# A change to a kernel

A Trainium2 kernel in raw Bass. Each change is traced through the code before it is run; then its result is given, and at the end why.

## The inputs

The reference program's inputs, by name, type and shape:

~~~text
x: float32 [1, 1024, 128]
ctx_1024: float32 [1, 6404, 128]
g_xattn: float32 [1]
g_ffn: float32 [1]
L0_xattn_Wq: float32 [128, 128]
L0_xattn_Wkv: float32 [16, 128]
L0_xattn_Wc: float32 [128, 128]
L0_ffn_rW1: float32 [128, 512]
L0_ffn_rb1: float32 [512]
L0_ffn_rW2: float32 [512, 512]
L0_ffn_rb2: float32 [512]
L0_ffn_rW3: float32 [512, 8]
L0_ffn_rb3: float32 [8]
L0_ffn_eW1: float32 [8, 128, 512]
L0_ffn_eb1: float32 [8, 512]
L0_ffn_eW2: float32 [8, 512, 128]
L0_ffn_eb2: float32 [8, 128]
~~~

## The kernel

This version passes the check below. Parts that the changes do not touch are left out, as marked.

~~~python
from contextlib import ExitStack
import concourse.bass as bass
from concourse import mybir
F32 = mybir.dt.float32
F32R = mybir.dt.float32r
BF16 = mybir.dt.bfloat16
U32 = mybir.dt.uint32
ALU = mybir.AluOpType
ACT = mybir.ActivationFunctionType
AX = mybir.AxisListType
P = 128
D = 128
TOK = 1024
NT = TOK // P
# ... lines 15 to 18 left out
H, DH = 16, 8
HALF = 512
# ... lines 21 to 24 left out
KH = HID // P
E, TOPK = 8, 2
CAP = int(TOK / E * 1.25)
SLOTS = E * CAP
NS = SLOTS // P
NG, GH = 4, 4
RS = 32
W = 256
NQ = TOK // W
TQ = W // P
HB = HALF // W
NCH = 8
CH_ENDS = [2 * -(-PAIRS * (c + 1) // (2 * NCH)) for c in range(NCH)]
CHUNKS = [(0 if c == 0 else CH_ENDS[c - 1], CH_ENDS[c]) for c in range(NCH)]
CHUNK = max(e - b for b, e in CHUNKS)
MID = CHUNKS[NCH // 2][0]
NKG = -(-PAIRS // HALF)
LOWEST = -3.0e38
LEAD = 5
FAR = 16384.0
def program(nc, x, ctx_mem, g_xattn, g_ffn, Wq, Wkv, Wc, rW1, rb1, rW2, rb2, rW3, rb3, eW1, eb1, eW2, eb2, out):
# ... lines 46 to 49 left out
    with ExitStack() as stack:
        def sb(name, shape, dt=F32):
            return stack.enter_context(nc.sbuf_tensor(name, shape, dt))
        def sem(name):
            return stack.enter_context(nc.semaphore(name))
        ps = stack.enter_context(nc.psum_tensor("ps", [P, 8 * HALF], F32))
        def bank(b, n=1):
            return ps[:, b * HALF:(b + n) * HALF]
        ident = sb("ident", [P, P])
# ... lines 59 to 62 left out
        C_WQ, C_WC, C_WKV, C_B, C_ROW = 0, 128, 256, 272, 320
# ... lines 64 to 82 left out
        attention = ExitStack()
        def sba(name, shape, dt=F32):
            return attention.enter_context(nc.sbuf_tensor(name, shape, dt))
        kv_nat = sba("kv_nat", [P, NKV, 2, D])
# ... lines 87 to 89 left out
        wq_nat = sba("wq_nat", [P, D])
        wkv_nat = sba("wkv_nat", [2 * DH, D])
        wc_nat = sba("wc_nat", [P, D])
        bias_nat = sba("bias_nat", [E * KH + 2 * KH + E, P])
# ... lines 94 to 108 stand in the diff
        best = sba("best", [P, 2, 2, 8])
        best8 = sba("best8", [P, 2, 2, 8])
        at8 = sba("at8", [P, 2, 2, 8], U32)
        later = sba("later", [P, 1])
        apart = sba("apart", [P, 1])
        at = sba("at", [P, 2], U32)
        pair = sba("pair", [P, 2, 2 * D])
# ... lines 116 to 121 left out
        own = sba("own", [P, P])
# ... lines 123 to 129 left out
        all_b = sba("all_b", [P, P], BF16)
# ... lines 131 to 144 left out
        k_a = sba("k_a", [P, 2, P], F32R)
# ... lines 146 to 149 left out
        k_low = sba("k_low", [P, 1])
# ... lines 151 to 153 left out
        mx = sba("mx", [P, NT, H])
        nm_hi = shared[0:H, 0:TOK]
        nm_lo = shared[0:H, TOK:2 * TOK]
        kd_a = shared[:, 2 * TOK:2 * TOK + HALF]
        kv_flat = kv_nat[:].rearrange("p t two d -> p (t two d)")
        m_all = (kv_flat[:, 0:PAIRS], kv_flat[:, PAIRS:2 * PAIRS])
        probs = kv_flat[:, 0:8 * W].rearrange("p (a j l) -> p a j l", a=2, j=GH)
# ... lines 161 to 164 left out
        rise = kv_flat[:, 16 * W:16 * W + 4 * HALF].rearrange("p (b k) -> p b k", b=4)
# ... lines 166 to 173 left out
        with ExitStack() as hidden:
            h1 = hidden.enter_context(nc.sbuf_tensor("h1", [P, KH, TOK], F32))
            h2 = hidden.enter_context(nc.sbuf_tensor("h2", [P, KH, TOK], F32))
# ... lines 177 to 188 left out
        place = sb("place", [P, TOPK * NT])
# ... lines 190 to 214 left out
        xn_rows = nc.dram_tensor("xn_rows", [TOK, D], F32)
        eo = sb("eo", [P, NS, 2, D], F32R)
        acc = sb("acc", [P, NT, D])
        fin = sb("fin", [P, NT, D])
        s_x = [sem(f"x_loaded{half}") for half in range(NL)]; s_kv = [sem(f"kv_loaded{j}") for j in range(6)]
        s_small = sem("small_loaded"); s_wql = sem("wq_loaded"); s_w = sem("weights_loaded")
        s_const = sem("pool_consts");
        s_cT = sem("consts_transposed"); s_cs = sem("consts_copied")
        s_ve = sem("variance_ready"); s_rstd = sem("rstd_ready"); s_xn = sem("xn_ready")
# ... lines 224 to 237 stand in the diff
        s_avT = sem("av_transposed"); s_att = sem("att_ready"); s_attT = sem("att_transposed"); s_attTs = sem("attT_copied")
        s_wc = sem("projected"); s_x1 = sem("x1_ready")
        s_dve = sem("dve_step"); s_dveb = sem("dve_attention_step"); s_pool = sem("pool_step")
        s_h1 = sem("h1_products"); s_h1s = sem("h1_ready"); s_h2 = sem("h2_products"); s_h2s = sem("h2_ready")
        s_r = sem("router_logits"); s_m8 = sem("router_sorted"); s_e8 = sem("router_exp")
        s_mask = sem("mask_ready"); s_pos = sem("positions_ready"); s_tok = sem("token_numbers_ready")
        s_xst = sem("xn_rows_stored"); s_pb = sem("place_picks_ready"); s_iw = sem("info_weights_ready"); s_pw = sem("weight_picks_ready"); s_inw = sem("info_weights_product"); s_in = sem("info_product")
        s_tokr = sem("slot_rows_ready"); s_rt = [sem(f"routed_gathered{t}") for t in range(NS)]
        s_dT = sem("routed_transposed"); s_dTs = sem("dT_copied")
        s_e1 = sem("expert_hidden_products"); s_e1s = sem("expert_hidden_ready")
        s_e2 = sem("expert_out_products"); s_e2s = sem("expert_out_ready")
        s_eT = sem("expert_out_turned"); s_eh = sem("expert_rows_rounded"); s_eo = sem("expert_rows_ready")
        s_cmb = sem("combined"); s_acc = sem("rows_added"); s_fin = sem("out_rows_ready"); s_out = sem("out_stored")
# ... lines 251 to 261 left out
        combine_at = lambda i: ((0, 1, 2, 7)[i // 2] * HALF + (i % 2) * 2 * D)
# ... lines 263 to 265 left out
        def max_jobs(T):
            units = H // (2 if T <= 4 else 1)
            jobs = []
            for i in range(NT):
                jobs += [(i, u) for u in range(units)]
                if i:
                    jobs.insert(len(jobs) - units + 1, (i - 1, None))
            return jobs + [(NT - 1, None)]
# ... lines 274 to 280 stand in the diff
            hu = 2 if T <= 4 else 1
            g, j = divmod(unit * hu, GH)
# ... lines 283 to 293 stand in the diff
            with eng.register("rows_" + str(eng.engine).split(".")[-1]) as reg:
                eng.wait_ge(s_count, 1)
                eng.reg_load(reg, n_rows[0:1, 0:1])
                n = eng.snap(reg, min_val=1, max_val=TOK)
# ... lines 298 to 305 left out
        def _(sp):
# ... lines 307 to 320 left out
            def minus_max_rows(T):
                for q, done in enumerate(max_turns(T)):
                    sp.wait_ge(s_p1u, done)
# ... lines 324 to 338 left out
        def _(pool):
# ... lines 340 to 356 left out
            for j in range(6):
                pool.wait_ge(s_kv[j], 16)
                r, tiles = (P, slice(j * KV_PIECE, (j + 1) * KV_PIECE)) if j < 5 else (TAIL, slice(NKV - 1, NKV))
                pool.tensor_tensor(kv_nat[0:r, tiles, 1, :], kv_nat[0:r, tiles, 1, :], kv_nat[0:r, tiles, 0, :],
                                   ALU.subtract).then_inc(s_kd, 1)
# ... lines 362 to 377 left out
            link(pool.tensor_tensor(k_low[:], ge[:, 5:6], ge[:, 6:7], ALU.subtract))
            link(pool.tensor_tensor(k_one[:], ge[:, 6:7], ge[:, 7:8], ALU.subtract))
            link(pool.tensor_scalar(q_sgn[:], q_low[:], -2.0, 1.0, ALU.mult, ALU.add))
            link(pool.tensor_scalar(k_sgn[:], k_low[:], -2.0, 1.0, ALU.mult, ALU.add))
            link(pool.memset(wq_rep[:], 0.0))
            pool.memset(wk_rep[:], 0.0).then_inc(s_const, 1)
            link(pool.memset(all_b[:], 1.0))
            link(pool.tensor_copy(below_b[:], below[:]))
            link(pool.memset(first[:], 0.0))
# ... lines 387 to 393 stand in the diff
                pool.tensor_tensor(q_rows[:, g, half * HALF:(half + 1) * HALF], q_x[:], q_a[:].bitcast(F32), ALU.add
                                   ).then_inc(s_q4u, 1)
            def index_of(i):
                link(pool.tensor_copy(at_f[:], at[:, i % 2:i % 2 + 1]))
                pool.wait_ge(s_dot, i + 1)
                link(pool.tensor_scalar(odd[:], dot[:, i % 2:i % 2 + 1], 0.0, None, ALU.is_gt))
                link(pool.tensor_scalar(idxf[:, i:i + 1], at_f[:], 2.0, odd[:, 0:1], ALU.mult, ALU.add))
                if i:
                    pool.wait_ge(s_row, i)
                pool.tensor_scalar(diag[:], ident[:], idxf[:, i:i + 1], None, ALU.mult).then_inc(s_diag, 1)
            def own_row(i):
# ... lines 405 to 407 left out
                pool.tensor_tensor(own[:], id_row[:, i * P:(i + 1) * P], not_earlier[:], ALU.add).then_inc(s_own, 1)
# ... lines 409 to 415 left out
            for i in range(NT):
# ... lines 417 to 428 left out
                pool.indirect_dma_start(out=pair[:, b2, :], out_offset=None, in_=kv_pairs,
                                        in_offset=bass.IndirectOffsetOnAxis(ap=at[:, b2:b2 + 1], axis=0)
                                        ).then_inc(s_pair[b2], 16)
# ... lines 432 to 434 left out
                pool.wait_ge(s_pair[b2], 16 * (i // 2 + 1))
                link(pool.tensor_tensor(pair[:, b2, D:], pair[:, b2, D:], pair[:, b2, 0:D], ALU.subtract))
                pool.wait_ge(s_qn, i // 4 + 1)
                pool.tensor_tensor(pair[:, b2, 0:D], pair[:, b2, D:], q_nat[:, i, :], ALU.mult).then_inc(s_dots, 1)
            first_of(NT - 2)
            def gather(T):
                pool.wait_ge(s_idxc, 1)
                for t in range(T):
                    if t >= 4:
                        pool.wait_ge(s_mT, t - 3)
# ... lines 445 to 452 stand in the diff
                t = slice(4 * half, 4 * half + 4)
                pool.tensor_tensor(rstd[:, t], var_eps[:, t], minus_half[:, t], ALU.pow).then_inc(s_rstd, 1)
            pool.wait_ge(s_x1, NT)
            link(pool.iota(tok1_i8[:], pattern=[[P, NT]], base=1, channel_multiplier=1))
# ... lines 457 to 459 left out
            for k in range(TOPK):
                link(pool.tensor_scalar(tile_of[:, k * NT:(k + 1) * NT], tok1[:], tok1[:, 0:1], 1.0 / P,
                                        ALU.subtract, ALU.mult))
# ... lines 463 to 473 left out
        def _(act):
# ... lines 475 to 519 left out
            for i in range(NT):
# ... lines 521 to 537 left out
                if i == 0:
# ... lines 539 to 547 left out
                    act.copy(wq_rep[:, :, 0:3 * DH].rearrange("p h (r d) -> p h r d", r=3),
                             consts[:, C_WQ:C_WQ + D].rearrange("p (h d) -> p h d", h=H).unsqueeze(2)
                             .broadcast_to([P, H, 3, DH])).then_inc(s_cs, 1)
            side_jobs(NT)
            index_row(NT - 1)
            def hidden_rows(layer, half, k):
                src, done, to, c = ((s_h1, s_h1s, h1, C_B + E * KH) if layer == 1 else
# ... lines 555 to 557 left out
                act.activation(to[:, k, half * HALF:(half + 1) * HALF], bank(n % 4), ACT.Relu,
                               bias=consts[:, c + k:c + k + 1]).then_inc(done, 1)
            def attention_act(T):
                for t in range(T + 1):
# ... lines 562 to 564 left out
                    if t:
                        act.wait_ge(s_mkv, t)
                        if t >= 3:
                            act.wait_ge(s_kb, t - 2)
                        b = 2 + (t - 1) % 2
                        act.activation(k_a[:, (t - 1) % 2, :], ps[:, b * HALF:b * HALF + P], ACT.Identity,
                                       scale=k_sgn[:, 0:1], bias=k_one[:, 0:1]).then_inc(s_ka, 1)
                act.wait_ge(s_kdp, 1)
                act.activation(kd_a[:, 0:T * P // 2], ps[:, 0:T * P // 2], ACT.Identity, scale=k_sgn[:, 0:1]
                               ).then_inc(s_kda, 1)
# ... lines 575 to 584 stand in the diff
                    q, g = divmod(group, NG)
                    act.wait_ge(s_avd, (group + 1) * T)
                    if q >= 2:
                        act.wait_ge(s_avT, TQ * (q - 1))
                    act.copy(av[:, q % 2, g, :], ps[:, 6 * HALF:6 * HALF + W]).then_inc(s_avc, 1)
                for period in range(1, NQ + 2):
                    for s in range(steps):
                        if period == NQ + 1 and s - 1 in HIDDEN_AT and s != 3:
                            for layer, k in HIDDEN_AT[s - 1]:
                                hidden_rows(layer, 0, k)
                        if period >= 2 and s >= 3 and (s - 3) % 4 == 0 and (s - 3) // 4 < TQ:
                            act.wait_ge(s_attT, TQ * (period - 2) + (s - 3) // 4 + 1)
                            act.copy(attT[:], ps[:, 7 * HALF:7 * HALF + P]).then_inc(s_attTs, 1)
                        take = jobs_at(T, (period - 1) * steps + s) if period <= NQ else ()
                        for m in take[:1]:
                            rise_of(m)
                        if period <= NQ:
                            u = (period - 1) * steps + s
                            if u >= 2:
# ... lines 604 to 610 stand in the diff
                            rise_of(m)
                        u = (period - 1) * steps + s
                        if u and s % T == 0 and u // T <= NQ * NG:
                            copy_av(u // T - 1)
                        if period == NQ + 1 and s == 0:
                            act.wait_ge(s_xT, NL + 1)
                            act.copy(xnT[:, 0:HALF], bank(4)).then_inc(s_xTs, 1)
                        if period == NQ + 1 and s == 3:
# ... lines 619 to 623 left out
            act.copy(xnT[:, HALF:], bank(5)).then_inc(s_xTs, 1)
# ... lines 625 to 629 left out
            act.activation(e8[:], below_top[:], ACT.Exp).then_inc(s_e8, 1)
            for e in range(E + 2):
# ... lines 632 to 642 left out
                if e >= 2 and e - 2 in groups:
                    act.wait_ge(s_iw, 1)
                    act.wait_ge(s_eT, groups.index(e - 2) + 1)
                    for n, t in enumerate(done_with[e - 2]):
                        act.activation(eo[:, t, 0, :], ps[:, 6 * HALF + n * P:6 * HALF + (n + 1) * P], ACT.Identity,
                                       scale=info[:, 1, t:t + 1]).then_inc(s_eh, 1)
        @block.vector
        def _(dve):
# ... lines 651 to 693 left out
            def hits_of(i):
# ... lines 695 to 701 left out
                dve.tensor_scalar(junk[:, 0:P], own[:], idxf[:, i:i + 1], 0.0, ALU.is_equal, ALU.add,
                                  accum_out=hits_b[:, i:i + 1]).then_inc(s_hits, 1)
# ... lines 704 to 755 left out
            link(dve.tensor_scalar(junk[:, 0:P], own[:], idxf[:, i:i + 1], 0.0, ALU.is_equal, ALU.add,
                                   accum_out=hits_b[:, i:i + 1]))
# ... lines 758 to 778 left out
            for i in range(NT):
                dve.tensor_scalar(pick_p[:, i, :], iota1[:], slot_p[:, i:i + 1], None, ALU.is_equal).then_inc(s_pk, 1)
# ... lines 781 to 783 left out
            dve.tensor_scalar(pad[:], row_c[:, 2, :], -1.0, 1.0, ALU.mult, ALU.add).then_inc(s_dve, 1)
# ... lines 785 to 789 left out
            def attention_dve(T):
# ... lines 791 to 795 left out
                for t in range(T):
                    n[0] += 1
                    if t:
                        dve.wait_ge(s_dveb, n[0] - 1)
                    dve.tensor_scalar(junk[:], id_row[:], row_f[:, t:t + 1], 0.0, ALU.is_equal, ALU.add,
# ... lines 801 to 807 stand in the diff
                        dve.wait_ge(s_mTs, T)
                        dve.tensor_tensor(memT_d[:, 0:hk], memT[:, hk:2 * hk], memT[:, 0:hk], ALU.subtract
# ... lines 810 to 855 stand in the diff
                for m in jobs_at(T, -1):
                    max_job(m)
                for period in range(1, NQ + 2):
                    for s in range(steps):
                        if period >= 2 and s >= 2 and s % 2 == 0 and (s - 2) // 4 < TQ:
                            i = TQ * (period - 2) + (s - 2) // 4
                            if (s - 2) % 4 == 0:
                                dve.wait_ge(s_avT, i + 1)
                                a = bank(7).rearrange("p (h d) -> p h d", h=H)
                                link(dve.reciprocal(rden[:], a[:, :, DH]))
                                dve.tensor_tensor(att[:].rearrange("p (h d) -> p h d", h=H), a[:, :, 0:DH],
                                                  rden[:].unsqueeze(2).broadcast_to([P, H, DH]), ALU.mult
                                                  ).then_inc(s_att, 1)
                            else:
                                dve.wait_ge(s_wc, i + 1)
                                dve.scalar_tensor_tensor(out=x1[:, i, :], in0=ps[:, 7 * HALF:7 * HALF + D],
                                                         scalar=gates[:, 0:1], in1=x_sb[:, i, :],
                                                         op0=ALU.mult, op1=ALU.add).then_inc(s_x1, 1)
# ... lines 874 to 959 left out
            for k in range(3):
                last = dve.tensor_tensor(pick_w[:, :, k, :], pick_a[:],
# ... lines 962 to 999 left out
        def _(pe):
# ... lines 1001 to 1004 left out
            def turn_kv(jobs):
                for k in jobs:
# ... lines 1007 to 1009 left out
                    for t in range(4 * g, min(4 * g + 4, NKV)):
                        pe.wait_ge(s_kd, t // KV_PIECE + 1)
                        r = P if t < NKV - 1 else TAIL
                        col = (6 + part) * HALF + (t - 4 * g) * P
                        last = pe.transpose(ps[:, col:col + r], kv_nat[0:r, t, part, :], ident[0:r, 0:r])
                    last.then_inc(s_kvT, 1)
            def turn_x(half):
                pe.wait_ge(s_xn, 4 * (half + 1))
                for t in range(4):
                    last = pe.transpose(ps[:, q_bank[half] * HALF + t * P:q_bank[half] * HALF + (t + 1) * P],
                                        xn[:, 4 * half + t, :], ident[:])
                last.then_inc(s_xT, 1)
# ... lines 1022 to 1025 left out
            def project_q_nat(half):
                pe.wait_ge(s_qlo, half + 1)
                for t in range(4):
                    last = pe.matmul(ps[:, 6 * HALF + t * P:6 * HALF + (t + 1) * P],
                                     xnT[:, half * HALF + t * P:half * HALF + (t + 1) * P], consts[:, C_WQ:C_WQ + D],
                                     start=True, stop=True)
                last.then_inc(s_qnp, 1)
# ... lines 1033 to 1039 left out
            def small_operands():
                pe.wait_ge(s_const, 2)
                pe.wait_ge(s_small, 16 * 9)
                pe.wait_ge(s_klo, 2 * NKG)
                pe.transpose(ps[:, b7 + C_WC:b7 + C_WC + D], wc_nat[:], ident[:])
                pe.transpose(ps[:, b7 + C_WKV:b7 + C_WKV + 2 * DH], wkv_nat[:], ident[0:2 * DH, 0:2 * DH])
                nb = E * KH + 2 * KH + E
# ... lines 1047 to 1055 stand in the diff
                    pe.wait_ge(s_rowc, i)
                else:
                    pe.wait_ge(s_qn, NL)
                pe.matmul(ps[:, 6 * HALF:6 * HALF + P], ones[:], diag[:], start=True, stop=True).then_inc(s_row, 1)
# ... lines 1060 to 1068 left out
            for i in range(NT):
                q_h, q_l = q_hi[:, i * P:(i + 1) * P], q_lo[:, i * P:(i + 1) * P]
                for c, (start, end) in enumerate(CHUNKS):
# ... lines 1072 to 1078 left out
                    if m >= 3:
                        pe.wait_ge(s_scu, m - 2)
                    for part, done in ((1, s_scd), (0, s_sc)):
# ... lines 1082 to 1086 left out
                        pe.matmul(o, q_l, hi, start=False, stop=True).then_inc(done, 1)
                    if c == 2 and i >= 1:
                        side_jobs(i)
                    if i == 1 and c == 0:
                        pe.wait_ge(s_qn, 1)
# ... lines 1092 to 1096 left out
                if i == 0:
                    pe.wait_ge(s_klo, 2 * NKG)
                    project_q_nat(0)
                    small_operands()
# ... lines 1101 to 1109 stand in the diff
            pe.matmul(sl, below_b[:], first[:], start=True, stop=False)
            pe.matmul(sl, all_b[:], seen_f[:], start=False, stop=True).then_inc(s_slot, 1)
            keep_clock(3, 8, all_b)
            for i in range(NT):
                pe.wait_ge(s_pk, i + 1)
                last = pe.matmul(ps[:, 5 * HALF:5 * HALF + 3 * NT], pick_p[:, i, :],
                                 pick_t[:, i].rearrange("p k t -> p (k t)"), start=(i == 0), stop=(i == NT - 1))
            last.then_inc(s_rows, 1)
            keep_clock(3, 10, all_b)
            def hidden_products(layer, half, k):
# ... lines 1120 to 1128 left out
                for c in range(KH):
                    last = pe.matmul(bank(n % 4), rw2_sb[:, c, k * P:(k + 1) * P], h1[:, c, cols],
                                     start=(c == 0), stop=(c == KH - 1))
                last.then_inc(s_h2, 1)
            def turn_xn(half):
                pe.wait_ge(s_xn, NT + 4 * (half + 1))
                for t in range(4):
                    last = pe.transpose(ps[:, (4 + half) * HALF + t * P:(4 + half) * HALF + (t + 1) * P],
                                        xn[:, 4 * half + t, :], ident[:])
                last.then_inc(s_xT, 1)
            def attention_pe(T):
                for t in range(T + 1):
# ... lines 1141 to 1145 left out
                    if t:
                        k = t - 1
                        pe.wait_ge(s_mTs, t)
                        if k >= 2:
                            pe.wait_ge(s_kb, k - 1)
# ... lines 1151 to 1158 left out
                hk = T * P // 2
                pe.wait_ge(s_md, 1)
                pe.matmul(ps[:, 0:hk], wk_rep[:].rearrange("p j r -> p (j r)"), memT_d[:, 0:hk], start=True, stop=True
                          ).then_inc(s_kdp, 1)
                keep_clock(6, 7, all_b)
                pe.wait_ge(s_kb, T)
                pe.wait_ge(s_kdb, 1)
                pe.wait_ge(s_q4u, NT)
                jobs, steps, n = max_jobs(T), NG * T, 0
                hu = 2 if T <= 4 else 1
                def weigh(u):
                    group, t = divmod(u, T)
                    pe.wait_ge(s_ex, (GH // HB) * (u + 1))
                    if t == 0 and group:
                        pe.wait_ge(s_avc, group)
                    for j in range(GH):
                        last = pe.matmul(ps[RS * j:RS * (j + 1), 6 * HALF:6 * HALF + W], v_ext[:, t, :],
# ... lines 1176 to 1208 stand in the diff
                    for s in range(steps):
                        take = jobs_at(T, (period - 1) * steps + s) if period <= NQ else ()
                        for m in take[:1]:
                            max_job(m)
                        if period <= NQ:
                            q = period - 1
                            g, t = divmod(s, T)
# ... lines 1216 to 1229 stand in the diff
                            max_job(m)
                        u = (period - 1) * steps + s
                        if 1 <= u <= NQ * steps:
                            weigh(u - 1)
# ... lines 1234 to 1240 stand in the diff
                            i = TQ * (period - 2) + (s - 1) // 4
                            part = (s - 1) % 4
                            if part == 0:
                                pe.wait_ge(s_avc, NG * (period - 1))
                                if i:
                                    pe.wait_ge(s_x1, i)
                                for g in range(NG):
                                    last = pe.transpose(ps[:, b7 + g * P:b7 + (g + 1) * P],
                                                        av[:, period % 2, g, (i % TQ) * P:(i % TQ + 1) * P], ident[:])
                                last.then_inc(s_avT, 1)
                            elif part == 1:
                                pe.wait_ge(s_att, i + 1)
                                pe.transpose(ps[:, b7:b7 + P], att[:], ident[:]).then_inc(s_attT, 1)
# ... lines 1254 to 1266 left out
            def router_products(tiles):
                for i in tiles:
                    pe.wait_ge(s_h2s, KH * (i // 4 + 1))
                    for c in range(KH):
                        o = (6 + i // 4) * HALF + (i % 4) * E
                        last = pe.matmul(ps[:, o:o + E], h2[:, c, i * P:(i + 1) * P],
# ... lines 1273 to 1286 left out
            for i in range(TOPK * NT):
                pe.wait_ge(s_pb, i + 1)
                last = pe.matmul(ps[:, 5 * HALF:5 * HALF + 2 * NS], pick_b[:, i, :],
# ... lines 1290 to 1293 left out
            def slot_free(item):
                if item >= 2:
                    before = item - 2
# ... lines 1297 to 1310 left out
            for e in range(E + 3):
                if e == 1:
                    pe.wait_ge(s_pw, 1)
                    for i in range(TOPK * NT):
                        last = pe.matmul(ps[:, 6 * HALF:6 * HALF + 3 * NS], pick_b[:, i, :],
                                         pick_w[:, i].rearrange("p k s -> p (k s)"), start=(i == 0), stop=(i == TOPK * NT - 1))
                    last.then_inc(s_inw, 1)
                for k in range(KH):
# ... lines 1319 to 1324 left out
                    if 1 <= e <= E:
# ... lines 1326 to 1328 left out
                        last = pe.matmul(ps[:, 5 * HALF:5 * HALF + CAP], ew2_sb[:, e - 1, k, :], hh[:, (e - 1) % 2, k, :],
# ... lines 1330 to 1336 left out
                if e >= 2 and e - 2 in groups:
# ... lines 1338 to 1342 left out
                    for n, t in enumerate(done_with[e - 2]):
                        last = pe.transpose(ps[:, 6 * HALF + n * P:6 * HALF + (n + 1) * P], eoT[:, t * P:(t + 1) * P], ident[:])
                    last.then_inc(s_eT, 1)
                if e >= 3 and e - 3 in groups:
                    pe.wait_ge(s_eo, rows_done)
                    for t in done_with[e - 3]:
                        for i in range(NT):
                            c = combine_at(i)
                            last = pe.matmul(ps[:, c:c + 2 * D], get[:, t, i * P:(i + 1) * P],
# ... lines 1352 to 1372 left out
~~~

## The check

Each version is built for the chip and then run in the instruction-level simulator with its race detector on. The run must end, and the outputs must be finite and agree with the reference within bounds. A version can fail by a data race, a semaphore race, a deadlock, NaN or inf, wrong values, a read of memory that it has not written, or a refusal by the build. The simulator fills memory that was never written with NaN and refuses most reads of bytes that still belong to an earlier tile.

## Change 1, to the kernel above

~~~diff
--- before.py
+++ after.py
@@ -94,15 +94,14 @@
         row10 = sba("row10", [1, E + 2])
         wq_rep = sba("wq_rep", [P, H, RS])
         wk_rep = sba("wk_rep", [P, GH, RS])
-        kd_blk = sba("kd_blk", [P, GH, HALF], F32R)
+        kd_rows = sba("kd_rows", [P, HALF], F32R)
         q_rows = sba("q_rows", [P, NG, TOK], F32R)
-        with ExitStack() as early:
-            gain = early.enter_context(nc.sbuf_tensor("gain", [P, 3, CHUNK], F32))
-            q_nat = early.enter_context(nc.sbuf_tensor("q_nat", [P, NT, D], F32))
-            q_a = early.enter_context(nc.sbuf_tensor("q_a", [P, HALF], F32R))
-            pick_p = early.enter_context(nc.sbuf_tensor("pick_p", [P, NT, P], BF16))
-            q_x = early.enter_context(nc.sbuf_tensor("q_x", [P, HALF], F32))
-        k_blk = sba("k_blk", [P, GH, TOK], F32R)
+        gain = sba("gain", [P, 3, CHUNK])
+        q_nat = sba("q_nat", [P, NT, D])
+        q_a = sba("q_a", [P, HALF], F32R)
+        pick_p = sba("pick_p", [P, NT, P], BF16)
+        q_x = sba("q_x", [P, HALF])
+        k_rows = sba("k_rows", [P, TOK], F32R)
         q_hi = sba("q_hi", [P, TOK], F32R)
         q_lo = sba("q_lo", [P, TOK], F32R)
         part_i = sba("part_i", [P, 1], mybir.dt.int32)
@@ -224,14 +223,14 @@
         s_xT = sem("xn_transposed"); s_xTs = sem("xnT_copied"); s_qp = sem("q_projected")
         s_qhi = sem("q_hi_ready"); s_qlo = sem("q_lo_ready")
         s_kvT = sem("kv_transposed"); s_khi = sem("kvt_hi_ready"); s_klo = sem("kvt_lo_ready")
-        s_sc = sem("scores_ready"); s_scd = sem("score_gains_product"); s_rl = sem("gains_ready"); s_qn = sem("q_nat_ready"); s_pair = [sem("pair0_gathered"), sem("pair1_gathered")]; s_kd = sem("pairs_differenced"); s_qnp = sem("q_nat_product"); s_dots = sem("pair_products_ready"); s_kz = sem("key_blocks_zeroed"); s_scu = sem("scores_used"); s_idx = sem("idx_ready")
+        s_sc = sem("scores_ready"); s_scd = sem("score_gains_product"); s_rl = sem("gains_ready"); s_qn = sem("q_nat_ready"); s_pair = [sem("pair0_gathered"), sem("pair1_gathered")]; s_kd = sem("pairs_differenced"); s_qnp = sem("q_nat_product"); s_dots = sem("pair_products_ready"); s_scu = sem("scores_used"); s_idx = sem("idx_ready")
         s_diag = sem("diag_ready"); s_row = sem("id_row_product"); s_rowc = sem("id_row_copied")
         s_q4 = sem("q_rows_product"); s_qa = sem("q_rows_rounded"); s_q4u = sem("q_rows_ready"); s_own = sem("own_row_ready"); s_at = sem("winning_pair_ready"); s_dot = sem("dot_ready"); s_hits = sem("hits_ready")
         s_first = sem("first_ready"); s_slot = sem("slots_product"); s_pk = sem("picks_ready")
         s_rows = sem("rows_product"); s_count = sem("row_count_ready"); s_idxc = sem("row_list_ready")
         s_mem = [sem(f"mem_gathered{j}") for j in range(4)]
         s_mT = sem("mem_transposed"); s_mTs = sem("memT_copied"); s_mkv = sem("mkv_product")
-        s_ka = sem("keys_rounded"); s_kb = sem("mkv_ready"); s_md = sem("memT_differences"); s_kdp = sem("key_differences_product"); s_kda = sem("key_differences_rounded"); s_kdb = sem("key_difference_blocks"); s_p1d = sem("rises_product"); s_p1r = sem("rises_ready")
+        s_ka = sem("keys_rounded"); s_kb = sem("mkv_ready"); s_md = sem("memT_differences"); s_kdp = sem("key_differences_product"); s_kda = sem("key_differences_rounded"); s_kdb = sem("key_difference_blocks"); s_p1r = sem("rises_ready")
         s_p1 = sem("logits_for_max_ready"); s_p1u = sem("logits_for_max_used")
         s_nmrow = [sem(f"minus_max_row{L}") for L in range(NQ)]
         s_lg = sem("logits_ready"); s_ex = sem("probs_ready"); s_avd = sem("av_done"); s_avc = sem("av_copied")
@@ -274,7 +273,11 @@
         def by_rise(T, m):
             return max_jobs(T)[m][1] is not None and m in jobs_at(T, -1)
         def place_of(T, m):
-            return m % (4 if m in jobs_at(T, -1) else 2)
+            return m % 4 if m in jobs_at(T, -1) else 0
+        def banks_of(T, m):
+            return 2 if T <= 4 and max_jobs(T)[m][1] is not None else 1
+        def banks_used(T, m):
+            return sum(banks_of(T, k) for k in range(m))
         def rises_before(T, m):
             return sum(by_rise(T, k) for k in range(m))
         def heads_of(T, unit):
@@ -283,11 +286,11 @@
             return g, j, j + hu
         def max_turns(T):
             jobs = max_jobs(T)
-            return [jobs.index((TQ * (q + 1) - 1, None)) + 1 for q in range(NQ)]
+            return [banks_used(T, jobs.index((TQ * (q + 1) - 1, None)) + 1) for q in range(NQ)]
         def jobs_at(T, step):
             n, steps = len(max_jobs(T)), NQ * NG * T
             def upto(x):
-                return min(n, max_turns(T)[0] + LEAD + -(-(x + 1) * n // steps))
+                return min(n, max_jobs(T).index((TQ - 1, None)) + 1 + LEAD + -(-(x + 1) * n // steps))
             return range(0 if step < 0 else upto(step - 1), upto(step))
         HIDDEN_AT = {0: [(1, 0)], 1: [(1, 1), (1, 2)], 2: [(1, 3)], 4: [(2, 0)], 6: [(2, 1)], 8: [(2, 2)]}
         def by_count(eng, emit):
@@ -387,7 +390,6 @@
             link(pool.memset(seen_f[:], 0.0))
             link(pool.memset(hits_a[:], 0.0))
             pool.memset(v_ext[:], 0.0)
-            pool.memset(kd_blk[:].bitcast(F32), 0.0)
             def low_queries(k):
                 g, half = k // NL, k % NL
                 pool.wait_ge(s_qa, k + 1)
@@ -445,8 +447,6 @@
                     pool.indirect_dma_start(out=mem[:, t, :], out_offset=None, in_=kv,
                                             in_offset=bass.IndirectOffsetOnAxis(ap=row_u[:, t:t + 1], axis=0)
                                             ).then_inc(s_mem[t % 4], 16)
-                    if t == 2:
-                        pool.memset(k_blk[:].bitcast(F32)[:, :, 0:T * P], 0.0).then_inc(s_kz, 1)
             by_count(pool, gather)
             for half in range(NL):
                 pool.wait_ge(s_ve, NL + half + 1)
@@ -575,10 +575,15 @@
                 steps, n = NG * T, 0
                 def rise_of(m):
                     if by_rise(T, m):
-                        act.wait_ge(s_p1d, rises_before(T, m) + 1)
-                        w = (2 if T <= 4 else 1) * T * P // 2
-                        b = (2 * place_of(T, m) + 1) * HALF
-                        act.activation(rise[:, place_of(T, m), 0:w], ps[:, b:b + w], ACT.Relu).then_inc(s_p1r, 1)
+                        act.wait_ge(s_p1, banks_used(T, m) + banks_of(T, m))
+                        hk = T * P // 2
+                        if T <= 4:
+                            d = bank(2 * place_of(T, m), 2).rearrange("p (h k) -> p h k", h=2)[:, :, hk:2 * hk]
+                            act.activation(rise[:, place_of(T, m), 0:2 * hk].rearrange("p (h k) -> p h k", h=2), d,
+                                           ACT.Relu).then_inc(s_p1r, 1)
+                        else:
+                            b = (2 * place_of(T, m) + 1) * HALF
+                            act.activation(rise[:, place_of(T, m), 0:hk], ps[:, b:b + hk], ACT.Relu).then_inc(s_p1r, 1)
                 for m in jobs_at(T, -1):
                     rise_of(m)
                 def copy_av(group):
@@ -604,7 +609,8 @@
                                 act.wait_ge(s_avd, u - 1)
                             for b in range(GH // HB):
                                 act.wait_ge(s_lg, n + 1)
-                                act.activation(probs[:, u % 2, b * HB:(b + 1) * HB, :], bank(4 + n % 2), ACT.Exp,
+                                lg = bank(2 + 2 * (n % 2), 2).rearrange("p (h l) -> p h l", h=2)[:, :, 0:W]
+                                act.activation(probs[:, u % 2, b * HB:(b + 1) * HB, :], lg, ACT.Exp,
                                                scale=SCALE).then_inc(s_ex, 1)
                                 n += 1
                         for m in take[1:]:
@@ -801,7 +807,6 @@
                                       accum_out=uses[:, t:t + 1]).then_inc(s_dveb, 1)
                 dve.wait_ge(s_dveb, n[0])
                 link(dve.tensor_tensor(weight_v[:, 0:T], uses[:, 0:T], row_c[:, 2, 0:T], ALU.mult))
-                dve.wait_ge(s_kz, 1)
                 hk = T * P // 2
                 for t in range(T):
                     if t == T - 1:
@@ -810,46 +815,40 @@
                                           ).then_inc(s_md, 1)
                     dve.wait_ge(s_ka, t + 1)
                     c, b, bv = slice(t * P, (t + 1) * P), (2 + t % 2) * HALF, (4 + t % 2) * HALF
-                    for j in range(GH):
-                        r = slice(RS * j, RS * (j + 1))
-                        dve.scalar_tensor_tensor(out=k_blk[r, j, c], in0=ps[r, b:b + P], scalar=k_low[r, 0:1],
-                                                 in1=k_a[r, t % 2, :].bitcast(F32), op0=ALU.mult, op1=ALU.add)
+                    dve.scalar_tensor_tensor(out=k_rows[:, c], in0=ps[:, b:b + P], scalar=k_low[:, 0:1],
+                                             in1=k_a[:, t % 2, :].bitcast(F32), op0=ALU.mult, op1=ALU.add)
                     dve.tensor_copy(v_ext[:, t, DH:DH + 1], weight_v[:, t:t + 1])
                     dve.tensor_scalar(v_ext[:, t, 0:DH], ps[:, bv:bv + DH], weight_v[:, t:t + 1], None, ALU.mult
                                       ).then_inc(s_kb, 1)
                 dve.wait_ge(s_kdp, 1)
                 dve.wait_ge(s_kda, 1)
-                for j in range(GH):
-                    r = slice(RS * j, RS * (j + 1))
-                    last = dve.scalar_tensor_tensor(out=kd_blk[r, j, 0:hk], in0=ps[r, 0:hk], scalar=k_low[r, 0:1],
-                                                    in1=kd_a[r, 0:hk].bitcast(F32), op0=ALU.mult, op1=ALU.add)
-                last.then_inc(s_kdb, 1)
+                dve.scalar_tensor_tensor(out=kd_rows[:, 0:hk], in0=ps[:, 0:hk], scalar=k_low[:, 0:1],
+                                         in1=kd_a[:, 0:hk].bitcast(F32), op0=ALU.mult, op1=ALU.add).then_inc(s_kdb, 1)
                 jobs, steps = max_jobs(T), NG * T
-                hu = 2 if T <= 4 else 1
                 def max_job(m):
                     i, unit = jobs[m]
-                    dve.wait_ge(s_p1, m + 1)
+                    done, place = banks_used(T, m), place_of(T, m)
                     if unit is not None and by_rise(T, m):
+                        dve.wait_ge(s_p1, done + banks_of(T, m))
                         dve.wait_ge(s_p1r, rises_before(T, m) + 1)
                         g, j0, j1 = heads_of(T, unit)
                         for j in range(j0, j1):
-                            b, k = 2 * place_of(T, m) * HALF + (j - j0) * hk, slice((j - j0) * hk, (j - j0 + 1) * hk)
-                            last = dve.tensor_tensor_reduce(out=rise[:, place_of(T, m), k], in0=ps[:, b:b + hk],
-                                                            in1=rise[:, place_of(T, m), k], scale=1.0, scalar=LOWEST,
-                                                            op0=ALU.add, op1=ALU.max,
-                                                            accum_out=mx[:, i, NG * j + g:NG * j + g + 1])
-                        last.then_inc(s_p1u, 1)
+                            b, k = (2 * place + j - j0) * HALF, slice((j - j0) * hk, (j - j0 + 1) * hk)
+                            dve.tensor_tensor_reduce(out=rise[:, place, k], in0=ps[:, b:b + hk],
+                                                     in1=rise[:, place, k], scale=1.0, scalar=LOWEST,
+                                                     op0=ALU.add, op1=ALU.max,
+                                                     accum_out=mx[:, i, NG * j + g:NG * j + g + 1]).then_inc(s_p1u, 1)
                     elif unit is not None:
                         g, j0, j1 = heads_of(T, unit)
-                        if hu == 2:
-                            sc = bank(2 * place_of(T, m), 2).rearrange("p (h k) -> p h k", h=2)[:, :, 0:T * P]
-                            to = mx[:, i, :].rearrange("p (j g) -> p j g", j=GH)[:, j0:j1, g]
-                        else:
-                            sc, to = bank(2 * place_of(T, m), 2), mx[:, i, NG * j0 + g:NG * j0 + g + 1]
-                        dve.tensor_reduce(to, sc, AX.X, ALU.max).then_inc(s_p1u, 1)
+                        for j in range(j0, j1):
+                            dve.wait_ge(s_p1, done + j - j0 + 1)
+                            b = (2 * place + j - j0) * HALF
+                            dve.tensor_reduce(mx[:, i, NG * j + g:NG * j + g + 1], ps[:, b:b + T * P], AX.X, ALU.max
+                                              ).then_inc(s_p1u, 1)
                     else:
+                        dve.wait_ge(s_p1, done + 1)
                         c = slice(i * P, (i + 1) * P)
-                        mt = ps[0:H, 2 * place_of(T, m) * HALF:2 * place_of(T, m) * HALF + P]
+                        mt = ps[0:H, 2 * place * HALF:2 * place * HALF + P]
                         link(dve.tensor_scalar(nm_hi[:, c], mt, -1.0, None, ALU.mult))
                         dve.scalar_tensor_tensor(out=nm_lo[:, c], in0=mt, scalar=-1.0, in1=nm_hi[:, c].bitcast(F32),
                                                  op0=ALU.mult, op1=ALU.subtract).then_inc(s_p1u, 1)
@@ -1047,9 +1046,10 @@
                 pe.transpose(ps[:, b7 + C_B:b7 + C_B + nb], bias_nat[:], ident[0:nb, 0:nb])
                 pe.matmul(ps[:, b7 + C_ROW:b7 + C_ROW + 10], ones[0:1, :], row10[:], start=True, stop=True
                           ).then_inc(s_cT, 1)
-            def keep_clock(b, n, some):
+            def keep_clock(b, n, some, wide=4):
                 for _ in range(n):
-                    pe.matmul(bank(b), some[:], some[:].unsqueeze(1).broadcast_to([P, 4, P]), start=True, stop=True)
+                    pe.matmul(ps[:, b * HALF:b * HALF + wide * P], some[:],
+                              some[:].unsqueeze(1).broadcast_to([P, wide, P]), start=True, stop=True)
             def index_row(i):
                 pe.wait_ge(s_diag, i + 1)
                 if i:
@@ -1101,9 +1101,9 @@
             side_jobs(NT)
             pe.wait_ge(s_first, 1)
             pe.wait_ge(s_scu, NT * NCH)
-            keep_clock(3, 16, all_b)
+            keep_clock(3, 24, all_b)
             index_row(NT - 1)
-            keep_clock(3, 7, all_b)
+            keep_clock(3, 5, all_b)
             pe.wait_ge(s_first, NT)
             pe.wait_ge(s_rowc, NT)
             sl = ps[:, 6 * HALF + P:6 * HALF + P + NT + 1]
@@ -1176,33 +1176,47 @@
                                          probs[:, u % 2, j, :], start=(t == 0), stop=(t == T - 1),
                                          skip_group_check=True)
                     last.then_inc(s_avd, 1)
+                opening = len(jobs_at(T, -1))
+                def bank_free(m, second):
+                    if m < opening:
+                        if m >= 4:
+                            pe.wait_ge(s_p1u, banks_used(T, m - 3))
+                        return
+                    if m == opening:
+                        pe.wait_ge(s_p1u, banks_used(T, opening))
+                        return
+                    before = m - 1
+                    while second and before > opening and banks_of(T, before) == 1:
+                        before -= 1
+                    both = second or T > 4
+                    pe.wait_ge(s_p1u, banks_used(T, before) + (banks_of(T, before) if both else 1))
                 def max_job(m):
                     i, unit = jobs[m]
-                    opening = len(jobs_at(T, -1))
+                    b = 2 * place_of(T, m)
+                    bank_free(m, False)
                     if m < opening:
-                        if m >= 4:
-                            pe.wait_ge(s_p1u, m - 3)
-                    else:
-                        pe.wait_ge(s_p1u, max(opening, m - 1))
+                        keep_clock(b, 2, all_b)
                     if unit is None:
-                        pe.wait_ge(s_p1u, m if m == len(jobs) - 1 else m - 1)
-                        pe.transpose(ps[0:H, 2 * place_of(T, m) * HALF:2 * place_of(T, m) * HALF + P], mx[:, i, :], ident[:]
-                                     ).then_inc(s_p1, 1)
+                        pe.wait_ge(s_p1u, banks_used(T, m if m == len(jobs) - 1 else m - 1))
+                        pe.transpose(ps[0:H, b * HALF:b * HALF + P], mx[:, i, :], ident[:]).then_inc(s_p1, 1)
                         return
                     g, j0, j1 = heads_of(T, unit)
-                    if by_rise(T, m):
-                        for b, keys, done in ((2 * place_of(T, m) + 1, kd_blk, s_p1d), (2 * place_of(T, m), k_blk, s_p1)):
-                            o = ps[:, b * HALF:b * HALF + hu * hk].rearrange("p (j k) -> p j k", j=hu)
-                            pe.matmul(o, q_rows[:, g, i * P:(i + 1) * P], keys[:, j0:j1, 0:hk], start=True, stop=True
-                                      ).then_inc(done, 1)
-                        return
                     for j in range(j0, j1):
+                        r, own = slice(RS * j, RS * (j + 1)), (b + j - j0) * HALF
+                        if j > j0:
+                            bank_free(m, True)
+                        tokens = q_rows[r, g, i * P:(i + 1) * P]
+                        if by_rise(T, m):
+                            gains = own + (hk if T <= 4 else HALF)
+                            pe.matmul(ps[:, gains:gains + hk], tokens, kd_rows[r, 0:hk], start=True, stop=True)
+                            pe.matmul(ps[:, own:own + hk], tokens, k_rows[r, 0:hk], start=True, stop=True
+                                      ).then_inc(s_p1, 1)
+                            continue
                         for c in range(0, T * P, HALF):
                             w = min(HALF, T * P - c)
-                            b = 2 * place_of(T, m) + j - j0 + c // HALF
-                            last = pe.matmul(ps[:, b * HALF:b * HALF + w], q_rows[:, g, i * P:(i + 1) * P],
-                                             k_blk[:, j, c:c + w], start=True, stop=True)
-                    last.then_inc(s_p1, 1)
+                            last = pe.matmul(ps[:, own + c:own + c + w], tokens, k_rows[r, c:c + w],
+                                             start=True, stop=True)
+                        last.then_inc(s_p1, 1)
                 for m in jobs_at(T, -1):
                     max_job(m)
                 for period in range(1, NQ + 2):
@@ -1216,14 +1230,15 @@
                             if s == 0:
                                 pe.wait_ge(s_nmrow[q], 32)
                             if period == 1 and s == 0:
-                                pe.wait_ge(s_p1u, len(jobs_at(T, -1)))
+                                pe.wait_ge(s_p1u, banks_used(T, opening))
                             for b in range(GH // HB):
                                 if n >= 2:
                                     pe.wait_ge(s_ex, n - 1)
+                                keep_clock(2 + 2 * (n % 2), 1, all_b, 2)
                                 for j in range(b * HB, (b + 1) * HB):
-                                    col = (4 + n % 2) * HALF + (j - b * HB) * W
-                                    last = pe.matmul(ps[:, col:col + W], k_blk[:, j, t * P:(t + 1) * P],
-                                                     q_rows[:, g, q * W:(q + 1) * W], start=True, stop=True)
+                                    r, col = slice(RS * j, RS * (j + 1)), (2 + 2 * (n % 2) + j - b * HB) * HALF
+                                    last = pe.matmul(ps[:, col:col + W], k_rows[r, t * P:(t + 1) * P],
+                                                     q_rows[r, g, q * W:(q + 1) * W], start=True, stop=True)
                                 last.then_inc(s_lg, 1)
                                 n += 1
                         for m in take[1:]:
@@ -1234,7 +1249,7 @@
                         if period == NQ + 1 and s == 0:
                             turn_xn(0)
                             pe.wait_ge(s_w, 16 * 5)
-                            pe.wait_ge(s_p1u, len(jobs))
+                            pe.wait_ge(s_p1u, banks_used(T, len(jobs)))
                             pe.wait_ge(s_nmrow[NQ - 1], 32)
                             pe.wait_ge(s_xTs, NL + 1)
                         if period >= 2 and s >= 1 and (s - 1) // 4 < TQ:
~~~

### Trace

1. The diff, hunk by hunk.
 - Buffers: `kd_blk` [P,4,512] becomes `kd_rows` [P,512]. `k_blk` [P,4,1024] becomes `k_rows` [P,1024]. `gain`, `q_nat`, `q_a`, `pick_p` and `q_x` leave the `early` stack and stay allocated.
 - Semaphores: `s_kz` and `s_p1d` go.
 - Helpers: `place_of` gives 0 after the opening; `banks_of` and `banks_used` are new; `max_turns` counts banks; `jobs_at` keeps its job index.
 - Pool: the `kd_blk` memset and the `k_blk` memset (with `s_kz`) go.
 - ACT: `rise_of` waits on `s_p1` and for T<=4 reads gains from two banks. The Exp reads banks 2-3 or 4-5.
 - - DVE: whole-height writes of `k_rows` and `kd_rows`; one `s_p1u` per head.
 - PE: `keep_clock` takes a width; the counts at bank 3 change; `bank_free` is added; max and logit products contract 32 rows; waits are in banks.

2. Space. Before: `kd_blk` 8192 B, plus the larger of `early` and `k_blk` (16384 B). `early` is `gain` 12*CHUNK, `q_nat` 4096, `q_a` 2048, `pick_p` 2048 and `q_x` 2048. PAIRS is left out. If a chunk fits a bank, CHUNK<=512 and `early` is at most 6144+10240=16384. After: at most 2048+16384+4096=22528 B against 24576 B before. The footprint does not grow. Later `sba` tensors move down by at least 2 KiB. How later buffers alias the attention region stands in lines left out.

3. Is the product the same? Before, `k_blk[r, j, c]` was non-zero only on rows 32j..32j+31, so a 128-row contraction used only those rows. Now `q_rows[r, ...]` against `k_rows[r, ...]` sums the same 32 rows. `wk_rep` is [P, GH, RS], so the key product covers all 128 partitions, and `k_a` and `k_low` are also P high. `k_rows[:, c]` gets every row, and `kd_rows[:, 0:hk]` likewise from `ps[:, 0:hk]`. The products read columns below T*P or hk, all written, after `pe.wait_ge(s_kb, T)` and `pe.wait_ge(s_kdb, 1)`. Zero fill is no longer needed.

4. Is a 32-row operand legal at partition 96? The Trainium skill's TensorE page permits tile rows at 0/32/64/96, matching the operands' start. Both operands use the same slice `r`, and the output starts at partition 0. This closes.

5. Do two row tiles meet in one bank? The PSUM page says different row tiles writing one bank at the same time collide. Logits: n even gives j=0 bank 2 and j=1 bank 3; n odd gives j=2 bank 4 and j=3 bank 5. Each bank sees one row tile. `keep_clock(2 + 2 * (n % 2), 1, all_b, 2)` writes columns 0-255 of the first bank using all rows, so it cannot run beside a row tile occupying the same rows. It comes after `pe.wait_ge(s_ex, n - 1)`, so ACT has left banks of n-2. The following start=True product overwrites the same 256 columns. Max jobs with T<=4: head j0 goes to bank b, head j0+1 to b+1. The gains share the bank with the same head's logits, hence the same row tile. For T>4 one head uses two banks. Reuse by another head must wait for `s_p1u`, examined next.

6. `bank_free`, T=4 (8 units of 2 banks). The jobs begin (0,0)..(0,7),(1,0),(0,None),(1,1)...; (1,None) is at index 18, so the opening is 19+5=24 jobs. m=0..3 take banks 0/1 to 6/7 with no wait. Among their earlier users: bank 0 key differences, closed by `s_kdb`; banks 2-5 keys and values, closed by `s_kb` T; bank 6 `keep_clock`, same PE queue. m=4 waits banks_used(1)=2: job 0 fully read. m=10 waits banks_used(7)=14: job 6 done. m=24 waits banks_used(24), everything. m=25: before=24, so the first bank waits for the banks before job 24 plus 1, and the second for plus 2. With a None job at k, job k+1's first bank waits for job k's single count; its second walks back to k-1 and waits for both of its banks. No bank is overwritten before its DVE read.

7. T=8 (16 units of 1 count, two banks). `banks_of` is 1 and `both` is true, so job m>opening waits for all of m-1. PE increments `s_p1` once after columns 0-511 and 512-1023; DVE waits `done + 1` and reads `ps[:, b:b + T * P]`. Counts agree.

8. `s_p1` counts. By-rise T<=4: one per head, so 2. Not by-rise: `last.then_inc(s_p1, 1)` inside the j loop, 2. None: 1. DVE waits `done + banks_of`, `done + j - j0 + 1` and `done + 1`. DVE gives `s_p1u` 2, 2 and 1. Only one engine increments each, and the TensorE page has matmuls completing in order, row tiles included. Could DVE and ACT read one bank together, now that T<=4 gains lie beside the logits? DVE waits `s_p1r`, which ACT gives after its read. ACT waits for both banks, so PE is not writing there. `rise` slot m%4 is rewritten only after `s_p1` of job m, which PE issued after `s_p1u` covered m-4. This closes.

9. None jobs need tile i of `mx` complete. Job m-1 is (i+1,0), and the wait banks_used(m-1) covers jobs up to m-2; the final None waits banks_used(m). SP's `max_turns` counts through (TQ(q+1)-1, None), whose last DVE write increments `s_p1u`. No wait exceeds what earlier jobs deliver, so no cycle appears.

10. `keep_clock(b, 2, all_b)` in the opening writes 512 columns of bank b after `bank_free(m, False)`, and before that job's own products. `all_b` was set by Pool long before. For a None job the transpose overwrites its own 128 columns. Nothing valid is lost. At bank 3, the longer call stands behind `pe.wait_ge(s_scu, NT * NCH)`.

11. Phase changes. Logits now use banks 2-5, where opening jobs lived. PE waits `s_p1u` for banks_used(T, opening) before the first, and later max jobs stay in banks 0-1. At period NQ+1, s=0, `weigh(NQ*steps-1)` waits for every `s_ex` before `turn_xn(0)` writes bank 4 and before hidden products use banks 0-3; banks_used(T, len(jobs)) clears 0-1.

12. What did `s_kz` order besides `k_blk`? `pool.memset(v_ext[:], 0.0)` has no increment, and DVE writes `v_ext` later; `s_kz` followed that memset. Is there another order? Pool later gives `s_own`, `s_diag` and `s_dots` in the index work. The row list that `attention_dve` starts from depends on indices Pool makes in `index_of`, whose `s_diag` leads to PE's `s_row`, and so to the row copies and hits. Each Pool core runs its share in order, so a later instruction's completion covers the memset. The exact DVE waits are left out, but the data path forces them. `k_rows` has no earlier writer and no longer shares bytes with `gain` or `q_nat`, so its part of the wait is not needed.

13. Operands. The ACT Exp input is [P,2,256] and the output `probs[:, u % 2, b*2:(b+1)*2, :]` is [P,2,256]. `d` is [P,2,hk] and so is its output. `tensor_tensor_reduce` has one PSUM input. The local name `own` in PE's `max_job` shadows the SBUF tensor only there. `hu` removed from DVE has no printed use left.

14. Forecast: the bank counts, row-tile banks and phase handovers all close. The riskiest new access is a row-tiled write into bank 0 or 1 while an earlier head's data is there; `pe.wait_ge(s_p1u, banks_used(T, before) + (banks_of(T, before) if both else 1))` closes it. What remains is the unprinted aliasing after the shift and the unprinted order for `v_ext`. A pass is expected.

Verdict before the run: it passes the check (chance of passing: 79 in 100).

### Result

The version passed the check. It also gave the right result on a Trainium2 chip.

## Why change 1 passed

A near version failed with a data race:

~~~text
PsumBankConflict: PSUM bank conflict (core 0): Activation READ(ps) and the earlier PE WRITE(ps) both use PSUM bank 6, partitions 0-31, and nothing orders them: the earlier instruction is PE instruction #591 and engine Activation is only synchronized with PE instructions through #577.
Prior Instruction I-5445 :  PE Matmult out=[dt.float32@ps_set+3072:[[4096, 128], [1, 512]]] in=[dt.bfloat16@all_b_set:[[128, 128], [0, 4], [1, 128]], dt.bfloat16@all_b_set:[[128, 128], [1, 128]]] start_tensor_calc=True stop_tensor_calc=True tile_size=(128, 128) tile_position=(0, 0) 
[cut]
~~~

From that version to this one:

~~~diff
--- before.py
+++ after.py
@@ -1195,4 +1195,6 @@
                     b = 2 * place_of(T, m)
                     bank_free(m, False)
+                    if m < opening:
+                        keep_clock(b, 2, all_b)
                     if unit is None:
                         pe.wait_ge(s_p1u, banks_used(T, m if m == len(jobs) - 1 else m - 1))
@@ -1218,5 +1220,4 @@
                 for m in jobs_at(T, -1):
                     max_job(m)
-                    keep_clock(6, 2, all_b)
                 for period in range(1, NQ + 2):
                     for s in range(steps):
~~~

The easiest place to break it is a clock-keeping product in a PSUM bank that another engine is still reading. In the opening, `place_of` gives m % 4, so job 3 owns banks 6 and 7. For T<=4, `rise_of` reads gains from both of its banks.

The near version ran `keep_clock(6, 2, all_b)` after every opening job. The message's PE write starts at 3072 = 6*512, spans 4*128 = 512 columns and reads `all_b`, which matches that call. The ACT read is not named further. Likely it is `rise_of` for a place-3 job: ACT had waited only for the job's products, and the filler came later on PE. The same filler also overwrites that job's scores in bank 6.

The passing version puts `keep_clock(b, 2, all_b)` after `bank_free(m, False)` and before the job's own products. From m=4 that wait is `banks_used(T, m - 3)`, so DVE has finished job m-4. DVE had itself waited on `s_p1r`, so ACT's read of the gains is finished too. The start=True products then replace the filler.

The rule is that accesses by two engines to one bank and quadrant must be ordered. It comes from the message and from the Trainium skill's PSUM page.

The trace in hindsight. The forecast was right. Step 10 decided it, with the `s_p1r` chain of step 8: the filler follows `bank_free` and precedes the job's own products. The counts of step 6 recount correctly: (1,None) at index 18, 24 opening jobs, waits of 2 and 14 banks. Step 14 named later writes to banks 0 and 1 as riskiest and quoted the line for m beyond the opening; the near version broke in the opening. Step 6 names no earlier user of bank 7. Step 2 assumed CHUNK<=512, and step 12 rested on left-out DVE waits for `v_ext`; the pass settles the build and the checked order for those.

To carry over. When filler matmuls are added to keep the PE clock up, check which job owns the target bank at that moment, and that the filler stands after the wait that frees the bank and before the owner's own products.
